# A change to a kernel

A Trainium2 kernel in Tile for eight cores. Each change is traced through the code before it is run; then its result is given, and at the end why.

## The inputs

From the reference program:

~~~python
kernel_name = 'mk_sandwich_d1_jaxref_r4_d6cbc8'
~~~

The reference program's inputs, by name, type and shape, before any split over the cores:

~~~text
L0_attn_x: bfloat16 [4, 1024, 256]
L0_attn_W_in: bfloat16 [512, 256]
L0_attn_conv_w: bfloat16 [256, 3]
L0_attn_W_x: bfloat16 [96, 256]
L0_attn_W_dt: bfloat16 [256, 64]
L0_attn_b_dt: bfloat16 [256]
L0_attn_A_log: bfloat16 [256, 16]
L0_attn_D_param: bfloat16 [256]
L0_attn_W_C: bfloat16 [256, 16]
L0_attn_W_out: bfloat16 [256, 256]
L0_ffn_gate_w: bfloat16 [8, 256]
L0_ffn_W1: bfloat16 [8, 256, 1024]
L0_ffn_b1: bfloat16 [8, 1024]
L0_ffn_W2: bfloat16 [8, 1024, 256]
L0_ffn_b2: bfloat16 [8, 256]
L0_ffn_sW1: bfloat16 [256, 1024]
L0_ffn_sb1: bfloat16 [1024]
L0_ffn_sW2: bfloat16 [1024, 256]
L0_ffn_sb2: bfloat16 [256]
~~~

## The kernel

This version passes the check below. Parts that the changes do not touch are left out, as marked.

~~~python
from concourse import mybir
import concourse.bass as bass
from concourse.replica_groups import get_hbm_peer, logical_to_physical_core_id
from concourse.kernels.custom_comms.operand import get_peer_info
from concourse.libnrt import PhysicalAddress
F32 = mybir.dt.float32
BF = mybir.dt.bfloat16
ALU = mybir.AluOpType
AF = mybir.ActivationFunctionType
POOL = mybir.EngineType.Pool
ENG = mybir.EngineType
T, D, N, R, H, F, E = 1024, 256, 16, 64, 256, 1024, 8
L = 512
NCH = T // L
HL = L // 2
TB = HL // 128
KS = 3
C = 96
EPS = 1e-5
DTEPS = 1e-5
def input_shard_spec():
    return {
        "L0_attn_x": (("core_a", "core_b"), None, None),
        "L0_attn_W_dt": ("hbm", None),
        "L0_attn_b_dt": ("hbm",),
        "L0_attn_A_log": ("hbm", None),
        "L0_attn_D_param": ("hbm",),
        "L0_attn_W_C": ("hbm", None),
    }
def rank_pa(arm, r):
    base = arm.logical - arm.logical % 8
    phys = logical_to_physical_core_id(base + r, arm.node_id_4)
    return PhysicalAddress.from_phys(phys % 128, node_id=arm.node_id_4)
def kernel(tc, ins, outs):
    nc = tc.nc
    from contextlib import ExitStack
    with ExitStack() as ctx:
        _body(ctx, tc, nc, ins, outs)
def _body(ctx, tc, nc, ins, outs):
    I = lambda n: ins["L0_attn_" + n]
    G = lambda n: ins["L0_ffn_" + n]
    V, S, P_, PE = nc.vector, nc.scalar, nc.gpsimd, nc.tensor
    cst = ctx.enter_context(tc.sbuf_pool(name="cst", bufs=1))
    drm = ctx.enter_context(tc.tile_pool(name="drm", bufs=1, space=bass.MemoryType.DRAM))
    wk = ctx.enter_context(tc.sbuf_pool(name="wk", bufs=2))
    ps = ctx.enter_context(tc.psum_pool(name="ps", bufs=1))
    def psum(tag, shape, dt=F32):
        return ps.tile(shape, dt, name=tag, tag=tag, bufs={"w": 4, "bx": 2, "ss": 1, "acc": 1}[tag])
    spid = nc.sync.partition_id()
    sh = spid % 2
    x = I("x")[0]
    xt = wk.tile([128, 8, D], BF, name="xt", tag="p4", bufs=4)
    xv = x.rearrange("(j p) d -> p j d", p=128)
    nc.sync.dma_start(out=xt[:, 0:3], in_=xv[:, 0:3])
    nc.scalar.dma_start(out=xt[:, 3:5], in_=xv[:, 3:5])
    win = cst.tile([128, 4, D], BF, name="win")
    Win = I("W_in")
    cw = cst.tile([128, 2, 3], BF, name="cw")
    wxd = cst.tile([64, D], BF, name="wxd")
    wxb = cst.tile([16, D], BF, name="wxb")
    wxc = cst.tile([16, D], BF, name="wxc")
    wdt = cst.tile([128, R], BF, name="wdt")
    wc = cst.tile([128, N], BF, name="wc")
    vec = cst.tile([128, 2], BF, name="vec")
    alog = cst.tile([128, N], BF, name="alog")
    gw = cst.tile([8, H], BF, name="gw")
    nc.sync.dma_start(out=cw[:], in_=I("conv_w").rearrange("(k p) j -> p k j", p=128))
    nc.scalar.dma_start(out=win[:], in_=Win.rearrange("(k p) d -> p k d", p=128))
    wout = cst.tile([128, 2, D], BF, name="wout")
    nc.scalar.dma_start(out=wout[:], in_=I("W_out").rearrange("(k p) d -> p k d", p=128))
    nc.scalar.dma_start(out=alog[:], in_=I("A_log")[:, :])
    nc.sync.dma_start(out=wdt[:], in_=I("W_dt")[:, :])
    nc.sync.dma_start(out=wc[:], in_=I("W_C")[:, :])
    nc.sync.dma_start(out=wxd[:], in_=I("W_x")[0:64, :])
    nc.scalar.dma_start(out=wxb[:], in_=I("W_x")[64:80, :])
    nc.sync.dma_start(out=wxc[:], in_=I("W_x")[80:96, :])
    nc.sync.dma_start(out=xt[:, 5:8], in_=xv[:, 5:8])
    nc.sync.dma_start(out=gw[:], in_=G("gate_w")[:, :])
    with nc.allow_non_contiguous_dma(reason="per-partition vectors"):
        nc.sync.dma_start(out=vec[:, 0:1], in_=I("b_dt")[:].rearrange("(p o) -> p o", o=1))
        nc.sync.dma_start(out=vec[:, 1:2], in_=I("D_param")[:].rearrange("(p o) -> p o", o=1))
    xres = cst.tile([128, NCH, TB, D], BF, name="xres")
    for c in range(NCH):
        nc.sync.dma_start(
            out=xres[:, c],
            in_=x[bass.ds(sh * HL + c * L, HL), :].rearrange("(j p) d -> p j d", p=128))
    yr = cst.tile([128, NCH, HL], BF, name="yr")
    b1 = cst.tile([8, E, 128], BF, name="b1")
    nc.sync.dma_start(out=b1[:], in_=G("b1").rearrange("e (k f) -> k e f", k=8))
    sb1 = cst.tile([8, 128], BF, name="sb1")
    nc.sync.dma_start(out=sb1[:], in_=G("sb1").rearrange("(k f) -> k f", k=8))
    b2 = cst.tile([8, H], BF, name="b2")
    nc.sync.dma_start(out=b2[0:8], in_=G("b2")[:, :])
    sb2 = cst.tile([1, H], BF, name="sb2")
    nc.sync.dma_start(out=sb2[:], in_=G("sb2").rearrange("(o f) -> o f", o=1))
    sw1 = cst.tile([128, 2, F], BF, name="sw1")
    nc.sync.dma_start(out=sw1[:], in_=G("sW1").rearrange("(k p) f -> p k f", p=128))
    sw2 = cst.tile([128, 8, H], BF, name="sw2")
    nc.sync.dma_start(out=sw2[:], in_=G("sW2").rearrange("(k p) f -> p k f", p=128))
    wpd = drm.tile([NCH, 2 * E, HL], BF, name="wpd")
    big = drm.tile([NCH, 128, 8, TB, D], BF, name="big")
    w1 = cst.tile([128, E, 2, F], BF, name="w1")
    w2 = cst.tile([128, E, 8, H], BF, name="w2")
    def load_experts(es, after=None):
        for e in es:
            for dst, src in ((w1[:, e], G("W1")[e].rearrange("(k p) f -> p k f", p=128)),
                             (w2[:, e], G("W2")[e].rearrange("(k p) f -> p k f", p=128))):
                d = nc.sync.dma_start(out=dst, in_=src)
                if after is not None:
                    tc.add_manual_dep(d.ins, after.ins.name,
                                      mybir.DependencyInfo(mybir.DependencyClass.Sync, mybir.DependencyReason.DATA),
                                      reason="keeps the queues free for the exchange")
    load_experts(range(4))
    ident = cst.tile([128, 128], BF, name="ident")
    xnT = wk.tile([128, 2, T + 2], BF, name="xnT", tag="xnT", bufs=1)
    mhalf = cst.tile([128, 8], F32, name="mhalf")
    cmx = cst.tile([1, NCH], mybir.dt.int32, name="cmx")
    one1 = cst.tile([128, 1], F32, name="one1")
    zr = cst.tile([1, 128], BF, name="zr")
    tri = cst.tile([128, 128], BF, name="tri")
    ones = cst.tile([128, 128], BF, name="ones")
    io = cst.tile([128, C], F32, name="io")
    iop = cst.tile([128, 1], F32, name="iop")
    iob = cst.tile([128, C], BF, name="iob")
    sl = cst.tile([128, N], BF, name="sl")
    mv = cst.tile([128, 8, 2], F32, name="mv")
    rs = cst.tile([128, 8], F32, name="rs")
    cwf = cst.tile([128, 2, 3], F32, name="cwf")
    dg = cst.tile([128, 2, 3, 128], BF, name="dg")
    wcv = wk.tile([128, 2, 2, 3, 128], BF, name="wcv", tag="Pm", bufs=1)
    wdtT = cst.tile([64, 128], BF, name="wdtT")
    wcT = cst.tile([16, 128], BF, name="wcT")
    wbg = cst.tile([128, 48], BF, name="wbg")
    wbT = wbg[:, 0:32].rearrange("p (k n) -> p k n", k=2)
    gT = wbg[:, 32:48].rearrange("p (k n) -> p k n", k=2)
    wdc = cst.tile([128, 2, 2, 128], BF, name="wdc")
    vecf = cst.tile([128, 2], F32, name="vecf")
    xs = cst.tile([128, 2, T], BF, name="xs")
    sp = cst.tile([128, T], F32, name="sp")
    sz = cst.tile([128, NCH, TB, D], BF, name="sz")
    wzT = cst.tile([128, 2, D], BF, name="wzT")
    woT = cst.tile([128, 2, D], BF, name="woT")
    gsn = cst.tile([128, 8], F32, name="gsn")
    bT = cst.tile([128, 72], F32, name="bT")
    sb1T = bT[:, 64:72]
    def ln_stats(in_ap, mv_ap):
        st = wk.tile([128, 6], F32, name="st", tag="st", bufs=8)
        V.bn_stats(out=st[:], in_=in_ap)
        V.bn_aggr(out=mv_ap, in_=st[:])
    def rstd(out_ap, var_ap, eps=EPS):
        w = out_ap.shape[1]
        ve = wk.tile([128, 8], F32, name="ve", tag="ve", bufs=4)
        P_.tensor_scalar(out=ve[:, 0:w], in0=var_ap, scalar1=eps, scalar2=None, op0=ALU.add)
        P_.tensor_tensor(out=out_ap, in0=ve[:, 0:w], in1=mhalf[:, 0:w], op=ALU.pow)
    def attn_xn(lo_, hi_):
        for j in range(lo_, hi_):
            V.tensor_scalar(out=xt[:, j], in0=xt[:, j], scalar1=mv[:, j, 0:1], scalar2=rs[:, j:j + 1],
                            op0=ALU.subtract, op1=ALU.mult)
    def attn_tr(lo_, hi_, copy=None):
        j = lo_
        while j < hi_:
            w = min(2, hi_ - j)
            pt = psum("w", [128, 2, 256])
            for hb in range(2):
                for i in range(w):
                    PE.matmul(pt[:, hb, i * 128:(i + 1) * 128], xt[:, j + i, hb * 128:(hb + 1) * 128], ident[:],
                              start=True, stop=True)
            (copy or S.copy)(xnT[:, :, 1 + j * 128:1 + (j + w) * 128], pt[:, :, 0:w * 128])
            j += w
    na = cst.tile([128, N], F32, name="na")
    nab = cst.tile([128, N], F32, name="nab")
    def xs_mm(pt, t0, w, k, lo_=0, hi_=6):
        for i in range(lo_, hi_):
            hb, j = i // 3, i % 3
            PE.matmul(pt, wcv[:, hb, k, j], xnT[:, hb, t0 + j:t0 + j + w], start=i == 0, stop=i == 5)
    def tanh_(pt, w=512):
        e_ = wk.tile([128, 512], F32, name="sil", tag="f2k", bufs=4)
        S.activation(e_[:, 0:w], pt, AF.Tanh)
        return e_[:, 0:w]
    def silu_mult(out, pt, e_):
        V.scalar_tensor_tensor(out=out, in0=e_, scalar=1.0, in1=pt, op0=ALU.add, op1=ALU.mult)
    def dt_mm(t0, w):
        pt = psum("w", [128, 512])
        for k in range(2):
            PE.matmul(pt[:, 0:w], wdc[:, k, 0], xs[:, k, t0:t0 + w], start=k == 0, stop=k == 1)
        return pt
    def sp_in(pt, w):
        m = wk.tile([128, 512], F32, name="spm", tag="f2k", bufs=4)
        V.tensor_scalar(out=m[:, 0:w], in0=pt[:, 0:w], scalar1=vecf[:, 0:1], scalar2=40.0, op0=ALU.add, op1=ALU.min)
        return m
    def sp_exp(m, w):
        S.activation(m[:, 0:w], m[:, 0:w], AF.Exp)
    def sp_ln(m, w):
        S.activation(m[:, 0:w], m[:, 0:w], AF.Ln, bias=one1[:])
    def sp_out(pt, m, t0, w):
        V.scalar_tensor_tensor(out=sp[:, t0:t0 + w], in0=pt[:, 0:w], scalar=vecf[:, 0:1], in1=m[:, 0:w], op0=ALU.add, op1=ALU.max)
    def tr_weight(src, dst, sc):
        pt = psum("w", [128, 512])
        for hb in range(2):
            for k in range(2):
                PE.matmul(pt[:, hb * 256 + k * 128:hb * 256 + (k + 1) * 128], src(k, hb), ident[:], start=True, stop=True)
        S.activation(dst[:], pt[:].rearrange("p (h e) -> p h e", h=2), AF.Copy, scale=sc)
    def z_mm(c):
        pt = psum("acc" if c else "w", [128, 512])
        for tb in range(TB):
            for hb in range(2):
                PE.matmul(pt[:, tb * 256:(tb + 1) * 256],
                          xnT[:, hb, bass.ds(ph * HL + (1 + c * L + tb * 128), 128)],
                          wzT[:, hb], start=hb == 0, stop=hb == 1)
        return pt
# ... lines 211 to 214 left out
    G_ = [(0, n, 0, L // 2) for n in range(KS)] + [(0, n, L // 2, L) for n in range(KS)]
    G_ += [(0, n, 0, L) for n in range(KS, N)]
    S1 = len(G_)
    G_ += [(1, n, 0, L) for n in range(N)]
    def exps(lo_, hi_):
        for s in range(lo_, hi_):
            c, n, a, b = G_[s]
            if a == 0:
                Ans[c, n] = wk.tile([128, L], F32, name="An", tag="An", bufs=16)
            S.activation(Ans[c, n][:, a:b], sp[:, c * L + a:c * L + b], AF.Exp, bias=nab[:, n:n + 1], scale=na[:, n:n + 1])
    def prep_b(c, a=0, b=L):
        pt = psum("w", [128, 512])
        for q in range(a // 128, b // 128):
            for k in range(2):
                PE.matmul(pt[:, q * 16:(q + 1) * 16], xs[:, k, c * L + q * 128:c * L + (q + 1) * 128], wbT[:, k],
                          start=k == 0, stop=k == 1)
        return pt
    def prep_b2(c, pt, a=0, b=L):
        if a == 0:
            Us[c, "bt"] = wk.tile([128, L // 128, N], BF, name="bt", tag="bt", bufs=2)
        Us[c, "btq"] = b
        q0, q1 = a // 128, b // 128
        V.tensor_copy(Us[c, "bt"][:, q0:q1], pt[:, q0 * 16:q1 * 16].rearrange("p (q n) -> p q n", n=N))
    def prep_u(c, a=0, b=L, ev=None):
        if a == 0:
            Us[c, "u"] = wk.tile([128, L], BF, name="u", tag="u", bufs=1)
            Us[c, "uT"] = wk.tile([128, L // 128, 128], BF, name="uT", tag="uT", bufs=2)
        u, uT = Us[c, "u"], Us[c, "uT"]
        V.scalar_tensor_tensor(out=u[:, a:b], in0=sp[:, c * L + a:c * L + b], scalar=DTEPS,
                               in1=xs[:, bass.ds(vh, 1), c * L + a:c * L + b].rearrange("p o t -> p (o t)"),
                               op0=ALU.add, op1=ALU.mult)
        pt = psum("w", [128, 512])
        for q in range(a // 128, b // 128):
            PE.matmul(pt[:, q * 128:(q + 1) * 128], u[:, q * 128:(q + 1) * 128], ident[:], start=True, stop=True)
        (ev or S.copy)(uT[:, a // 128:b // 128], pt[:, a:b].rearrange("p (q d) -> p q d", d=128))
    def prep_c(c):
        pt = psum("w", [128, 512])
        for k in range(2):
            PE.matmul(pt[:], wdc[:, k, 1], xs[:, k, c * L:(c + 1) * L], start=k == 0, stop=k == 1)
        cb = wk.tile([128, L], BF, name="cb", tag="cb", bufs=2)
        S.copy(cb[:], pt[:])
        Us[c, "cb"] = cb
    def diag(s):
        if ("dg", s) in Us or s >= len(G_):
            return
        c, n, a, b = G_[s]
        q0, q1 = a // 128, b // 128
        dgb = Us["dg", s] = wk.tile([128, L // 128, 128], BF, name="dgb", tag="dgb", bufs=4)
        P_.affine_select(out=dgb[:, q0:q1], in_=Us[c, "bt"][:, q0:q1, n:n + 1].to_broadcast([128, q1 - q0, 128]),
                         compare_op=ALU.is_equal, fill=0.0, base=0,
                         pattern=[[0, q1 - q0], [-1, 128]], channel_multiplier=1)
    def heat(pt, k):
        for _ in range(k):
            PE.matmul(pt[:], ident[:], xnT[:, 0, 0:512], start=True, stop=True)
    def bx_mm(s, hot=None):
        diag(s)
        c, n, a, b = G_[s]
        bx = Us["bx", s] = psum("bx", [128, L])
        heat(bx, 1 if hot is None else hot)
        for q in range(a // 128, b // 128):
            PE.matmul(bx[:, q * 128:(q + 1) * 128], Us[c, "uT"][:, q], Us["dg", s][:, q], start=True, stop=True)
    def ss_zero(ss):
        PE.matmul(ss[:], zr[:], ones[0:1, 0:1].to_broadcast([1, L]), start=True, stop=False)
    def scan_pe(s, ss, hot=None):
        c, n, a, b = G_[s]
        def acc():
            PE.matmul(ss[:, a:b], ident[:], Us.pop(("sn", s))[:, a:b], start=c == 1 and n == 0, stop=n == N - 1)
        if n == N - 1:
            acc()
        if s + 2 < len(G_):
            bx_mm(s + 2, hot)
        if n < N - 1:
            acc()
    def scan_dve(s):
        c, n, a, b = G_[s]
        sn = Us["sn", s] = wk.tile([128, L], BF, name="sn", tag="sn", bufs=3)
        Us["last"] = V.tensor_tensor_scan(out=sn[:, a:b], data0=Ans[c, n][:, a:b], data1=Us["bx", s][:, a:b],
                             initial=0.0 if c == 0 and a == 0 else sl[:, n:n + 1], op0=ALU.mult, op1=ALU.add)
        if c + 1 < NCH and b < L:
            P_.tensor_copy(sl[:, n:n + 1], sn[:, b - 1:b])
        if s + 3 < len(G_) and Us.get((G_[s + 3][0], "btq"), 0) >= G_[s + 3][3]:
            diag(s + 3)
        if c + 1 < NCH and b == L:
            P_.tensor_copy(sl[:, n:n + 1], sn[:, b - 1:b])
    def scan_y(c, ss):
        cb = Us[c, "cb"]
        y = wk.tile([128, 2, HL], BF, name="y", tag="y", bufs=2)
        for i, hh in ((0, 1 - vh), (1, vh)):
            t1 = wk.tile([128, HL], F32, name="t1", tag="f2k", bufs=4)
            V.tensor_tensor(out=t1[:], in0=ss[:, bass.ds(hh * HL, HL)], in1=cb[:, bass.ds(hh * HL, HL)], op=ALU.mult)
            V.scalar_tensor_tensor(out=y[:, i], in0=xs[:, bass.ds(vh, 1), bass.ds(hh * HL + c * L, HL)].rearrange("p o t -> p (o t)"),
                                   scalar=vecf[:, 1:2], in1=t1[:], op0=ALU.mult, op1=ALU.add)
            yield y
    def route(c, y, st):
        x1 = wk.tile([128, TB, H], F32, name="x1", tag="x1", bufs=2)
        hi = wk.tile([128, TB, H], BF, name="hi", tag="hi", bufs=2)
        xh = wk.tile([128, TB, H], BF, name="xh", tag="xh", bufs=1)
        lo = wk.tile([128, TB, H], BF, name="lo", tag="lo", bufs=1)
        gt = wk.tile([128, TB, H], F32, name="gt", tag="f2k", bufs=4)
        mv1 = wk.tile([128, 2, TB, 2], F32, name="mv1", tag="mv1", bufs=2)
        rs1 = wk.tile([128, 2, TB], F32, name="rs1", tag="rs1", bufs=2)
# ... lines 316 to 322 left out
        V.tensor_tensor(out=gt[:], in0=pt[:].rearrange("p (j d) -> p j d", j=TB), in1=sz[:, c], op=ALU.mult)
        for tb in range(TB):
            ln_stats(gt[:, tb], mv1[:, 0, tb])
        rstd(rs1[:, 0], mv1[:, 0, :, 1])
        yield "ln1"
        for tb in range(TB):
            V.tensor_scalar(out=gt[:, tb], in0=gt[:, tb], scalar1=mv1[:, 0, tb, 0:1], scalar2=rs1[:, 0, tb:tb + 1],
                            op0=ALU.subtract, op1=ALU.mult)
        V.tensor_tensor(out=xh[:], in0=gt[:], in1=xres[:, c], op=ALU.add)
        V.tensor_tensor(out=x1[:], in0=gt[:], in1=xres[:, c], op=ALU.add)
        xT = wk.tile([128, 2, 2, HL], BF, name="xT", tag="xT", bufs=1)
        def transp(src, dst, hot=0):
            pt = psum("w", [128, 512])
            if c == 0:
                heat(pt, hot)
            for hb in range(2):
                for tb in range(TB):
                    o = hb * HL + tb * 128
                    PE.matmul(pt[:, o:o + 128], src[:, tb, hb * 128:(hb + 1) * 128], ident[:], start=True, stop=True)
            S.copy(dst, pt[:].rearrange("p (k t) -> p k t", k=2))
        transp(xh, xT[:, 0], 6)
        V.tensor_tensor(out=lo[:], in0=x1[:], in1=xh[:], op=ALU.subtract)
        yield "xh"
        transp(lo, xT[:, 1], 1)
        for tb in range(TB):
            ln_stats(x1[:, tb], mv1[:, 1, tb])
        rstd(rs1[:, 1], mv1[:, 1, :, 1])
        yield "lo"
        pl = psum("w", [128, 512])
# ... lines 352 to 358 left out
        lg = wk.tile([128, TB, E], F32, name="lg", tag="lg", bufs=2)
# ... lines 360 to 362 left out
        m8 = wk.tile([128, TB, 8], F32, name="m8", tag="m8", bufs=2)
        i8 = wk.tile([128, TB, 8], mybir.dt.uint16, name="i8", tag="i8", bufs=2)
# ... lines 365 to 367 left out
        mk = wk.tile([128, 2, TB, E], F32, name="mk", tag="mk", bufs=2)
        mb = wk.tile([128, TB, E], BF, name="mb", tag="mb", bufs=2)
        V.tensor_tensor(out=mk[:], in0=io[:, 0:8].unsqueeze(1).unsqueeze(1).to_broadcast([128, 2, TB, E]),
                        in1=i8[:, :, 0:2].rearrange("p j k -> p k j").unsqueeze(3).to_broadcast([128, 2, TB, E]), op=ALU.is_equal)
        V.tensor_tensor(out=mb[:], in0=mk[:, 0], in1=mk[:, 1], op=ALU.add)
# ... lines 373 to 385 left out
        hT = wk.tile([128, 2, HL], BF, name="hT", tag="hT", bufs=2)
        transp(hi, hT[:], 0)
        st["hT"] = hT
        big_ = wk.tile([128, TB, E], F32, name="big_", tag="big_", bufs=2)
        V.tensor_scalar(out=big_[:], in0=mb[:], scalar1=-1024.0, scalar2=1024.0, op0=ALU.mult, op1=ALU.add)
        pos = wk.tile([128, TB, E], F32, name="pos", tag="pos", bufs=2)
        V.tensor_tensor(out=pos[:], in0=pp[:, 0:TB * 8].rearrange("p (j e) -> p j e", e=E), in1=big_[:], op=ALU.add)
        Pm = wk.tile([128, TB, E, C], BF, name="Pm", tag="Pm", bufs=1)
        wp = wk.tile([128, TB, 2, E], BF, name="wp", tag="wp", bufs=2)
        wtb, posb = wp[:, :, 0], wp[:, :, 1]
        V.tensor_copy(posb, pos[:])
        for hf in range(2):
            V.tensor_tensor(
                out=Pm[:, :, 4 * hf:4 * hf + 4], in0=iob[:].unsqueeze(1).unsqueeze(1).to_broadcast([128, TB, 4, C]),
                in1=posb[:, :, 4 * hf:4 * hf + 4].unsqueeze(3).to_broadcast([128, TB, 4, C]), op=ALU.is_equal)
        V.tensor_reduce(out=cmx[:, c:c + 1], in_=pp[0:1, TB * 8:TB * 8 + 8], op=ALU.max, axis=mybir.AxisListType.X)
        df = wk.tile([128, TB], F32, name="df", tag="df", bufs=2)
        V.tensor_tensor(out=df[:], in0=m8[:, :, 0], in1=m8[:, :, 1], op=ALU.subtract)
        V.tensor_tensor(out=df[:], in0=df[:], in1=rs1[:, 1], op=ALU.mult)
        th = wk.tile([128, TB], F32, name="th", tag="th", bufs=2)
        S.activation(th[:], df[:], AF.Tanh, scale=0.5)
        yield "th"
        wa = wk.tile([128, TB, 2], F32, name="wa", tag="wa", bufs=2)
        V.tensor_scalar(out=wa[:, :, 0], in0=th[:], scalar1=0.5, scalar2=0.5, op0=ALU.mult, op1=ALU.add)
        V.tensor_scalar(out=wa[:, :, 1], in0=th[:], scalar1=-0.5, scalar2=0.5, op0=ALU.mult, op1=ALU.add)
# ... lines 411 to 415 left out
        xg = wk.tile([128, 2, E, C], BF, name="xg", tag="xg", bufs=2)
# ... lines 417 to 425 left out
        wT = wk.tile([2 * E, HL], BF, name="wT", tag="wT", bufs=2)
        pt = psum("w", [128, 512])
        for tb in range(TB):
            PE.matmul(pt[0:2 * E, tb * 128:(tb + 1) * 128], wp[:, tb].rearrange("p k e -> p (k e)"), ident[:], start=True, stop=True)
        S.copy(wT[:], pt[0:2 * E, 0:HL])
        nc.sync.dma_start(out=wpd[c], in_=wT[:])
        pwb = [wk.tile([C, 2, 4, HL], BF, name="pwb", tag="p4", bufs=4) for _ in range(2)]
        for hf in range(2):
            src = wpd[c].rearrange("(k e) t -> k e t", k=2)[:, 4 * hf:4 * hf + 4].rearrange("k e t -> k (e t)")
            nc.sync.dma_start(out=pwb[hf][:].rearrange("p k e t -> p k (e t)"),
                              in_=src.unsqueeze(0).to_broadcast([C, 2, 4 * HL]))
        st.update(x1=x1, xg=xg, Pm=Pm, hi=hi, posb=posb, wtb=wtb, wtT=wT, pwb=pwb)
        yield "xg"
    def shared_units(c, st):
        u = []
        st["sg"] = sg = {}
        def w1u(f2):
            if f2 == 0:
                sg["t"] = wk.tile([128, 8, HL], BF, name="sg", tag="p4", bufs=4)
            pt = psum("w", [128, 512])
            for f in range(2):
                fb = 2 * f2 + f
                for hb in range(2):
                    PE.matmul(pt[:, f * HL:(f + 1) * HL], sw1[:, hb, fb * 128:(fb + 1) * 128], st["hT"][:, hb],
                              start=hb == 0, stop=hb == 1)
            for f in range(2):
                fb = 2 * f2 + f
                S.activation(sg["t"][:, fb], pt[:, f * HL:(f + 1) * HL], AF.Gelu, bias=sb1T[:, fb:fb + 1])
        def w2u(tb, fh):
            if tb == 0 and fh == 0:
                st["accp"] = psum("ss" if c else "acc", [128, TB, H])
                PE.matmul(st["accp"][:], ones[0:1, :], sb2[:].unsqueeze(1).to_broadcast([1, TB, H]), start=True, stop=False)
            for fb in range(4 * fh, 4 * fh + 4):
                PE.matmul(st["accp"][:, tb], sg["t"][:, fb, tb * 128:(tb + 1) * 128], sw2[:, fb], start=False, stop=False)
        return ([(0.55, lambda f2=f2: w1u(f2)) for f2 in range(4)], [(0.55, lambda tb=tb, fh=fh: w2u(tb, fh)) for tb in range(TB) for fh in range(2)])
    def expert_units(c, st):
        hgs, yss = {}, {}
        def b2m():
            for tb in range(TB):
                PE.matmul(st["accp"][:, tb], st["wtT"][0:E, tb * 128:(tb + 1) * 128], b2[:], start=False, stop=False)
        def smu(e):
            if e == 0:
                st["Sm"] = wk.tile([C, E, HL], BF, name="Sm", tag="p4", bufs=4)
            V.scalar_tensor_tensor(out=st["Sm"][:, e], in0=st["pwb"][e // 4][:, 1, e % 4], scalar=iop[0:C, 0:1], in1=st["pwb"][e // 4][:, 0, e % 4],
                                   op0=ALU.is_equal, op1=ALU.mult)
        def A(e, f4):
            if f4 == 0:
                hgs[e] = wk.tile([128, 8, C], BF, name="hg", tag="hg", bufs=2)
# ... lines 474 to 476 left out
            if pb:
                PE.matmul(pt[:, 0:4 * C], b1[:, e], ident[0:8, 4 * f4:4 * f4 + 4].unsqueeze(2).to_broadcast([8, 4, C]),
                          start=True, stop=False)
            for f in range(4):
# ... lines 481 to 487 left out
            if c == 0:
                for f in range(4):
                    q = e * 8 + 4 * f4 + f
                    S.activation(hg[:, 4 * f4 + f], pt[:, f * C:(f + 1) * C], AF.Gelu, bias=bT[:, q:q + 1])
                return
            hp = wk.tile([128, 4, C], F32, name="hp", tag="f2k", bufs=4)
# ... lines 494 to 496 left out
        pys = {}
        def B0(e):
            py = pys[e] = psum("w", [128, 512])
            for fb in range(4):
                PE.matmul(py[0:C, 0:H], hgs[e][:, fb], w2[:, e, fb], start=fb == 0, stop=False)
        def B(e):
            py = pys[e]
            for fb in range(4, 8):
                PE.matmul(py[0:C, 0:H], hgs[e][:, fb], w2[:, e, fb], start=False, stop=fb == 7)
            ys = yss[e] = wk.tile([C, H], BF, name="ys", tag="ys", bufs=2)
            S.copy(ys[:], py[0:C, 0:H])
        def Dm(e):
            for tb in range(TB):
                PE.matmul(st["accp"][:, tb], st["Sm"][:, e, tb * 128:(tb + 1) * 128], yss[e][:], start=False,
                          stop=e == E - 1 and tb == TB - 1)
        u = {}
        for e in range(E):
            u["A%d0" % e] = (0.45, lambda e=e: A(e, 0))
            u["A%d1" % e] = (0.45, lambda e=e: A(e, 1))
            u["b%d" % e] = (0.55, lambda e=e: B0(e))
            u["B%d" % e] = (0.55, lambda e=e: B(e))
            u["D%d" % e] = (0.3, lambda e=e: Dm(e))
            u["S%d" % e] = (0, lambda e=e: smu(e))
        u["b"] = (0.2, b2m)
        return u
    class Fill:
        def __init__(self):
            self.q = []
        def __call__(self, us):
            while self.q and us > 0.2:
                cost, fn = self.q.pop(0)
                fn()
                us -= cost
            return us
    def overflow(cnt, st):
        with tc.If(cnt > C, preferred_fallthrough_block=False):
            overflow_chunk(st)
    def overflow_chunk(st):
        with tc.For_i(0, E) as e:
            posr = wk.tile([128, TB], BF, name="posr", tag="posr", bufs=1)
            V.tensor_copy(posr[:].unsqueeze(2), st["posb"][:, :, bass.ds(e, 1)])
            with tc.For_i(1, -(-HL // C)) as r_:
                V.tensor_scalar(out=posr[:], in0=posr[:], scalar1=float(-C), scalar2=None, op0=ALU.add)
                Pr = wk.tile([128, TB, C], BF, name="Pr", tag="lo", bufs=1)
# ... lines 541 to 547 left out
                xr = wk.tile([128, 2, C], BF, name="xr", tag="xr", bufs=1)
                V.tensor_copy(xr[:], pt[:, 0:2 * C].rearrange("p (k c) -> p k c", k=2))
                pt = psum("w", [128, 512])
                for tb in range(TB):
                    PE.matmul(pt[0:C, tb * 128:(tb + 1) * 128], Pr[:, tb], ident[:], start=True, stop=True)
                for tb in range(TB):
                    PE.matmul(pt[0:C, HL:HL + 8], Pr[:, tb], st["wtb"][:, tb], start=tb == 0, stop=tb == TB - 1)
                Sr = wk.tile([C, HL], BF, name="Sr", tag="xh", bufs=1)
                wr = wk.tile([C, 8], F32, name="wr", tag="wr", bufs=1)
                V.tensor_copy(Sr[:], pt[0:C, 0:HL])
                V.tensor_copy(wr[:], pt[0:C, HL:HL + 8])
                wr1 = wk.tile([C, 1], F32, name="wr1", tag="wr1", bufs=1)
                V.tensor_copy(wr1[:], wr[:, bass.ds(e, 1)])
                hg = wk.tile([128, 8, C], BF, name="hgo", tag="hgo", bufs=1)
                for f4 in range(2):
                    pt = psum("w", [128, 512])
                    PE.matmul(pt[:, 0:4 * C], b1[:, bass.ds(e, 1)].rearrange("p o f -> p (o f)"),
                              ident[0:8, 4 * f4:4 * f4 + 4].unsqueeze(2).to_broadcast([8, 4, C]), start=True, stop=False)
                    for f in range(4):
                        fb = 4 * f4 + f
                        for hb in range(2):
                            PE.matmul(pt[:, f * C:(f + 1) * C],
                                      w1[:, bass.ds(e, 1), hb, fb * 128:(fb + 1) * 128].rearrange("p o f -> p (o f)"),
                                      xr[:, hb], start=False, stop=hb == 1 and f == 3)
                    S.activation(hg[:, 4 * f4:4 * f4 + 4], pt[:, 0:4 * C].rearrange("p (f c) -> p f c", f=4), AF.Gelu)
                py = psum("w", [128, 512])
                for fb in range(8):
                    PE.matmul(py[0:C, 0:H], hg[:, fb], w2[:, bass.ds(e, 1), fb].rearrange("p o f -> p (o f)"),
                              start=fb == 0, stop=fb == 7)
                ys = wk.tile([C, H], BF, name="yso", tag="u", bufs=1)
                S.activation(ys[:], py[0:C, 0:H], AF.Copy, scale=wr1[:])
                for tb in range(TB):
                    PE.matmul(st["accp"][:, tb], Sr[:, tb * 128:(tb + 1) * 128], ys[:], start=False, stop=False)
    def final(c, st):
        x1, acc = st["x1"], [st["accp"][:, tb] for tb in range(TB)]
        mv2 = wk.tile([128, TB, 2], F32, name="mv2", tag="mv2", bufs=2)
        rs2 = wk.tile([128, TB], F32, name="rs2", tag="rs2", bufs=2)
        ob = wk.tile([128, TB, H], BF, name="ob", tag="ob", bufs=2)
        of = wk.tile([128, TB, H], F32, name="of", tag="f2k", bufs=4)
        st["ob"] = ob
        for tb in range(TB):
            ln_stats(acc[tb], mv2[:, tb])
        rstd(rs2[:], mv2[:, :, 1])
        yield
        for tb in range(TB):
            V.tensor_scalar(out=of[:, tb], in0=acc[tb], scalar1=mv2[:, tb, 0:1], scalar2=rs2[:, tb:tb + 1],
                            op0=ALU.subtract, op1=ALU.mult)
            V.tensor_tensor(out=ob[:, tb], in0=of[:, tb], in1=x1[:, tb], op=ALU.add)
    def exchange(cc, send_y, send_o):
        for arm in tc.SwitchCoreId([POOL], n=128):
            r = arm.logical % 8
            h = r & 1
            if send_y is not None:
                c, y = send_y
                p = get_hbm_peer(arm.pa)
                cc.remote_dma(yr[:, c], y[:, 0], remote_sem=cc.sems[c], pid=p.peer_pid,
                              routing_id=p.peer_routing_id, dma_engine_mask=p.peer_dma_mask)
            if send_o is not None:
                c, ob = send_o
                sem = cc.sems[NCH + c]
                if r != 0:
                    p = get_peer_info(arm.pa, rank_pa(arm, 0))
                    cc.remote_dma(big[c, :, r], ob[:], remote_sem=sem, pid=p.peer_pid,
                                  routing_id=p.peer_routing_id, dma_engine_mask=p.peer_dma_mask)
                else:
                    tot = sum(bin(get_peer_info(rank_pa(arm, q), arm.pa).peer_dma_mask).count("1") for q in range(1, 8))
                    cc.wait_inc(sem, tot, acquire=[big[c, :, 1:]])
        if send_y is not None:
            cc.wait_inc(cc.sems[send_y[0]], 16, acquire=[yr[:, send_y[0]]])
    def final_last(c, st):
        x1, acc = st["x1"], [st["accp"][:, tb] for tb in range(TB)]
        mv2 = wk.tile([128, TB, 2], F32, name="mv2", tag="mv2", bufs=2)
        rs2 = wk.tile([128, TB], F32, name="rs2", tag="rs2", bufs=2)
        nb = wk.tile([128, 1], F32, name="nb", tag="nb", bufs=1)
        ob = st["ob"] = wk.tile([128, TB, H], BF, name="ob", tag="ob", bufs=2)
        of = wk.tile([128, TB, H], F32, name="of", tag="f2k", bufs=4)
        ln_stats(acc[0], mv2[:, 0])
        rstd(rs2[:, 0:1], mv2[:, 0:1, 1])
        ln_stats(acc[1], mv2[:, 1])
        rstd(rs2[:, 1:2], mv2[:, 1:2, 1])
        V.tensor_scalar(out=of[:, 0], in0=acc[0], scalar1=mv2[:, 0, 0:1], scalar2=rs2[:, 0:1], op0=ALU.subtract, op1=ALU.mult)
        V.tensor_tensor(out=ob[:, 0], in0=of[:, 0], in1=x1[:, 0], op=ALU.add)
        V.scalar_tensor_tensor(out=nb[:], in0=mv2[:, 1, 0:1], scalar=-1.0, in1=rs2[:, 1:2], op0=ALU.mult, op1=ALU.mult)
        S.activation(of[:, 1], acc[1], AF.Identity, bias=nb[:], scale=rs2[:, 1:2])
        yield
        V.tensor_tensor(out=ob[:, 1], in0=of[:, 1], in1=x1[:, 1], op=ALU.add)
    def send_block(cc, c, ob, tb):
        for arm in tc.SwitchCoreId([POOL], n=128):
            r = arm.logical % 8
            sem = cc.sems[NCH + c + tb]
            if r != 0:
                p = get_peer_info(arm.pa, rank_pa(arm, 0))
                cc.remote_dma(big[c, :, r, tb], ob[:, tb], remote_sem=sem, pid=p.peer_pid,
                              routing_id=p.peer_routing_id, dma_engine_mask=p.peer_dma_mask)
            else:
                tot = sum(bin(get_peer_info(rank_pa(arm, q), arm.pa).peer_dma_mask).count("1") for q in range(1, 8))
                cc.wait_inc(sem, tot, acquire=[big[c, :, 1:, tb]])
    def store_own(c, ob, tb):
        o = outs[0].rearrange("b (c h j p) d -> c j p b h d", c=NCH, h=2, p=128)[c, tb]
        with tc.If(spid == 0):
            nc.sync.dma_start(out=o[:, 0, 0], in_=ob[:, tb])
    def store_block(c, tb):
        o = outs[0].rearrange("b (c h j p) d -> c j p b h d", c=NCH, h=2, p=128)[c, tb]
        v = big[c, :, :, tb].rearrange("p (b h) d -> p b h d", h=2)
        with tc.If(spid == 0):
            nc.sync.dma_start(out=o[:, :, 1], in_=v[:, :, 1])
            nc.sync.dma_start(out=o[:, 1:4, 0], in_=v[:, 1:4, 0])
    def store(c, ob):
        o = outs[0].rearrange("b (c q p) d -> c p b q d", c=NCH, p=128)[c]
        with tc.If(spid == 0):
            nc.sync.dma_start(out=o[:, 0, 0:TB], in_=ob[:])
            nc.sync.dma_start(out=o[:, 0, TB:], in_=big[c, :, 1])
            for b in range(1, 4):
                nc.sync.dma_start(out=o[:, b], in_=big[c, :, 2 * b:2 * b + 2].rearrange("p h j d -> p (h j) d"))
    with tc.manual_schedule(engines={ENG.PE, ENG.Activation, ENG.DVE, ENG.Pool}):
        warm = wk.tile([128, 512], BF, name="warm", tag="y", bufs=2)
        V.memset(warm[:], 0.5)
        vh = nc.vector.partition_id() % 2
        ph = nc.tensor.partition_id() % 2
        wps = psum("acc", [128, 512])
        def warmup(k):
            for i in range(k):
                PE.matmul(wps[:], warm[:, 0:128], warm[:], start=True, stop=True)
        warmup(8)
        P_.memset(ident[:], 1.0)
        P_.affine_select(out=ident[:], in_=ident[:], compare_op=ALU.is_equal, fill=0.0, base=0,
                         pattern=[[-1, 128]], channel_multiplier=1)
        P_.memset(xnT[:, :, 0:1], 0.0)
        P_.memset(xnT[:, :, T + 1:T + 2], 0.0)
        P_.memset(mhalf[:], -0.5)
        P_.memset(one1[:], 1.0)
        P_.memset(zr[:], 0.0)
        P_.memset(ones[:], 1.0)
        P_.memset(tri[:], 1.0)
        P_.affine_select(out=tri[:], in_=tri[:], compare_op=ALU.is_gt, fill=0.0, base=0,
                         pattern=[[1, 128]], channel_multiplier=-1)
        P_.iota(io[:], [[1, C]], base=0, channel_multiplier=0, allow_small_or_imprecise_dtypes=True)
        P_.tensor_copy(iob[:], io[:])
        P_.iota(iop[:], [[0, 1]], base=0, channel_multiplier=1, allow_small_or_imprecise_dtypes=True)
        S.preload_act_table_set("exp_and_others")
        S.activation(na[:], alog[:], AF.Exp)
        for j in range(3):
            ln_stats(xt[:, j], mv[:, j])
        rstd(rs[:, 0:3], mv[:, 0:3, 1])
        for j in range(3, 5):
            ln_stats(xt[:, j], mv[:, j])
        rstd(rs[:, 3:5], mv[:, 3:5, 1])
        V.tensor_copy(cwf[:], cw[:])
        def wconv(k):
            for j in range(3):
                V.tensor_scalar(out=dg[:, k, j], in0=ident[:], scalar1=cwf[:, k, j:j + 1], scalar2=0.5, op0=ALU.mult, op1=ALU.mult)
        def wconv_mm(k):
            for hb in range(2):
                pt = psum("w", [128, 512])
                PE.matmul(pt[:, 0:384], win[:, k, hb * 128:(hb + 1) * 128], dg[:, k], start=True, stop=True)
                S.copy(wcv[:, hb, k], pt[:, 0:384].rearrange("p (j e) -> p j e", j=3))
        wconv(0)
        attn_xn(0, 3)
        wconv(1)
        attn_xn(3, 5)
        ptw = psum("ss", [128, 512])
        PE.matmul(ptw[0:64, 0:128], wdt[:], ident[:], start=True, stop=True)
        PE.matmul(ptw[0:16, 128:256], wc[:], ident[:], start=True, stop=True)
        S.copy(wdtT[:], ptw[0:64, 0:128])
        S.copy(wcT[:], ptw[0:16, 128:256])
        pz = psum("bx", [128, 512])
        for hb in range(2):
            for k in range(2):
                PE.matmul(pz[:, hb * 256 + k * 128:hb * 256 + (k + 1) * 128], win[:, 2 + k, hb * 128:(hb + 1) * 128], ident[:],
                          start=True, stop=True)
        wconv_mm(0)
        attn_tr(0, 2)
        attn_tr(2, 3)
        ptw = psum("ss", [128, 512])
        for k in range(2):
            PE.matmul(ptw[:, k * 256:k * 256 + 128], wxd[:, k * 128:(k + 1) * 128], wdtT[:], start=True, stop=True)
            PE.matmul(ptw[:, k * 256 + 128:k * 256 + 256], wxc[:, k * 128:(k + 1) * 128], wcT[:], start=True, stop=True)
        wconv_mm(1)
        ln_stats(xt[:, 5], mv[:, 5])
        attn_tr(3, 5, V.tensor_copy)
        S.copy(wdc[:], ptw[:].rearrange("p (k j d) -> p k j d", k=2, j=2))
        V.tensor_copy(vecf[:], vec[:])
        V.tensor_scalar(out=na[:], in0=na[:], scalar1=-1.0, scalar2=None, op0=ALU.mult)
        V.tensor_scalar(out=nab[:], in0=na[:], scalar1=DTEPS, scalar2=None, op0=ALU.mult)
        W2 = L // 2
        pa, ta = [], []
        def conv0(k, a):
            pa.append(psum("w", [128, 512]))
            xs_mm(pa[-1][:, 0:W2], a, W2, k)
            ta.append(tanh_(pa[-1][:, 0:W2], W2))
        def silu0(i):
            silu_mult(xs[:, i % 2, (i // 2) * W2:(i // 2 + 1) * W2], pa[i][:, 0:W2], ta[i])
        conv0(0, 0)
        silu0(0)
        conv0(1, 0)
        S.activation(wzT[:], pz[:].rearrange("p (h e) -> p h e", h=2), AF.Copy, scale=0.5)
        ln_stats(xt[:, 6], mv[:, 6])
        silu0(1)
        ptw = psum("acc", [128, 512])
        PE.matmul(ptw[:, 256:272], wxb[:, 0:128], ident[0:16, 0:16], start=True, stop=True)
        PE.matmul(ptw[:, 272:288], wxb[:, 128:256], ident[0:16, 0:16], start=True, stop=True)
        PE.matmul(ptw[:, 288:296], gw[:, 0:128], ident[0:8, 0:8], start=True, stop=True)
        PE.matmul(ptw[:, 296:304], gw[:, 128:256], ident[0:8, 0:8], start=True, stop=True)
        S.copy(wbg[:], ptw[:, 256:304])
        conv0(0, W2)
        ln_stats(xt[:, 7], mv[:, 7])
        rstd(rs[:, 5:8], mv[:, 5:8, 1])
        silu0(2)
        conv0(1, W2)
        S.preload_act_table_set("natural_log_exp_and_others")
        pda = dt_mm(0, W2)
        pb = prep_b(0, 0, W2)
# ... lines 760 to 772 left out
        def ex(k):
            exps(exps_q[0], exps_q[0] + k)
            exps_q[0] += k
        ss = psum("ss", [128, L])
        def hot(k):
            for _ in range(k):
                PE.matmul(ss[:], warm[:, 0:128], warm[:], start=True, stop=True)
# ... lines 780 to 801 left out
        cc = None
        for s in range(KS, S1):
            n = s - KS
            scan_dve(s)
# ... lines 806 to 814 left out
            if n == 6:
                S.preload_act_table_set("exp_and_others")
                e0 = tanh_(xs1[0][:])
                e1 = tanh_(xs1[1][:])
                ez0 = tanh_(ptz0[:])
                ex(KS + 14 - exps_q[0])
            if n == 9:
                silu_mult(xs[:, 0, L:2 * L], xs1[0][:], e0)
                silu_mult(xs[:, 1, L:2 * L], xs1[1][:], e1)
                ptd = dt_mm(L, L)
                S.preload_act_table_set("softplus")
                S.activation(sp[:, L:2 * L], ptd[:], AF.Softplus, bias=vecf[:, 0:1])
                S.preload_act_table_set("exp_and_others")
                ptb = prep_b(1)
                ex(S1 - exps_q[0])
            if n == 10:
                pt = psum("w", [128, 512])
                PE.matmul(pt[:, 64:72], sb1[:], ident[0:8, 0:8], start=True, stop=True)
                for e in range(E):
                    PE.matmul(pt[:, e * 8:(e + 1) * 8], b1[:, e], ident[0:8, 0:8], start=True, stop=True)
                for hb in range(2):
                    PE.matmul(pt[:, 72:80], ones[:], gT[:, hb], start=hb == 0, stop=hb == 1)
                S.copy(bT[:], pt[:, 0:72])
                S.activation(gsn[:], pt[:, 72:80], AF.Copy, scale=-1.0)
            if n == 11:
                silu_mult(sz[:, 0], ptz0[:].rearrange("p (j d) -> p j d", j=TB), ez0.rearrange("p (j d) -> p j d", j=TB))
                prep_b2(1, ptb)
                cc = ctx.enter_context(
                    tc.collective(replica_groups=[list(range(8))], shared_outs=[yr[:], big[:]], sems=2 * NCH + 1))
            if n == 12:
                prep_c(0)
            if n == 13:
                prep_u(1)
                tr_weight(lambda k, hb: wout[:, k, hb * 128:(hb + 1) * 128], woT, 1.0)
                ex(6)
        yg = scan_y(0, ss)
        y0 = next(yg)
        diag(S1 + 3)
        exchange(cc, (0, y0), None)
        next(yg)
        f0, f1 = {}, {}
        ss1 = psum("ss", [128, L])
        fill = Fill()
        pend = []
        nx = [0]
        def flush(hot=None):
            while pend:
                scan_pe(S1 + pend.pop(0), ss1, hot)
        def scans(k):
            for _ in range(k):
                if nx[0] < N:
                    scan_dve(S1 + nx[0])
                    pend.append(nx[0])
                    nx[0] += 1
        scans(1)
        load_experts(range(4, E), after=Us["last"])
        ex(6)
        nsc = {"proj": 0, "ln1": 1, "xh": 0, "lo": 1, "mb": 0, "th": 0, "pm": 0, "xg": 0}
        u0, u1 = expert_units(0, f0), expert_units(1, f1)
        sa0, sb0 = shared_units(0, f0)
        sa1, sb1_ = shared_units(1, f1)
        def pick(u, o):
            return [u[k] for k in o.split()]
        for lab in route(0, y0, f0):
            if lab == "xg":
                for _, fn in pick(u0, "A00 A01"):
                    fn()
            flush()
            if lab in ("ln1", "lo"):
                scans(1)
            if lab == "th":
                silu_mult(sz[:, 1], ptz1[:].rearrange("p (j d) -> p j d", j=TB), ez1.rearrange("p (j d) -> p j d", j=TB))
            if lab == "pm":
                scans(1)
            if lab == "xg":
                scans(1)
            if lab == "proj":
                ptz1 = z_mm(1)
            if lab == "xh":
                ex(2)
            if lab == "lo":
                ex(len(G_) - exps_q[0])
            if lab == "mb":
                S.preload_act_table_set("gelu_and_others")
                ez1 = tanh_(ptz1[:])
        rest = "S0 b0 B0 A20 A21 S1 S2 S3 b1 B1 D0"
        for e in range(3, E):
            rest += " A%d0 A%d1 b%d B%d D%d" % (e, e, e - 1, e - 1, e - 2)
        q0 = pick(u0, "A10 A11") + sa0 + pick(u0, "b0 B0 A20 A21 b1 B1") + sb0[0:1] + pick(u0, "A30")
        q0 += sb0[1:2] + pick(u0, "A31 S0 b2") + sb0[2:3] + pick(u0, "D0 B2 S1 A40") + sb0[3:4] + pick(u0, "A41 D1 S2 b3 B3 b D2 S3")
        for e in range(5, E):
            q0 += pick(u0, "A%d0 A%d1 b%d B%d D%d S%d" % (e, e, e - 1, e - 1, e - 2, e - 1))
        q0 += pick(u0, "S7")
        fill.q = q0 + pick(u0, "b7 B7") + sa1[0:1] + pick(u0, "D6") + sa1[1:2] + pick(u1, "A00 A01") + [(0, lambda: overflow(cnt0, f0))] + pick(u0, "D7") + sb1_[0:1]
        fill(0.9)
        flush(0)
        cr = 0
        while nx[0] < N:
            scans(1)
            cr = min(0.3, fill(0.62 + cr) or 0)
            flush(0)
            if nx[0] == 9:
                prep_c(1)
        cnt0 = nc.values_load(cmx[0:1, 0:1], min_val=0, max_val=HL)
        yg = scan_y(1, ss1)
        y1 = next(yg)
        exchange(cc, (1, y1), None)
        next(yg)
        fill(1.6)
        fl = {"proj": 0, "ln1": 4.8, "xh": 1.0, "lo": 2.4, "mb": 2.9, "th": 1.0, "pm": 0.8, "xg": 0}
        for lab in route(1, y1, f1):
            fill(fl[lab])
        fill(100)
        rest = ""
        for e in range(3, E):
            rest += " A%d0 A%d1 S%d b%d B%d D%d" % (e, e, e - 1, e - 1, e - 1, e - 2)
        fill.q = sa1[2:3] + pick(u1, "A10 A11") + sa1[3:4] + pick(u1, "b0 B0 A20 A21") + sb1_[1:2] + pick(u1, "b1 B1 S0 S1 b D0")
        cnts = []
        fill.q += [(0, lambda: cnts.append(nc.values_load(cmx[0:1, 1:2], min_val=0, max_val=HL)))]
        fill.q += sb1_[2:3] + pick(u1, rest + " S7 b7 B7 D6") + sb1_[3:4] + [(0, lambda: overflow(cnts[0], f1))] + pick(u1, "D7")
        fill(2.2)
        fin = final(0, f0)
        next(fin)
        fill(1.6)
        next(fin, None)
        exchange(cc, None, (0, f0["ob"]))
        fill(100)
        fin = final_last(1, f1)
        next(fin)
        send_block(cc, 1, f1["ob"], 0)
        for _ in fin:
            pass
    store(0, f0["ob"])
    with tc.manual_schedule(engines={ENG.SP, ENG.Pool}):
        store_own(1, f1["ob"], 0)
        store_own(1, f1["ob"], 1)
        send_block(cc, 1, f1["ob"], 1)
        store_block(1, 0)
        store_block(1, 1)
~~~

## The check

Each version is built for the chip and then run in the instruction-level simulator with its race detector on. The run must end, and the outputs must be finite and agree with the reference within bounds. A version can fail by a data race, a semaphore race, a deadlock, NaN or inf, wrong values, a read of memory that it has not written, or a refusal by the build. The simulator fills memory that was never written with NaN and refuses most reads of bytes that still belong to an earlier tile. Tile gives a tile its slot at its first write; tiles of one tag take their slots in the order in which the code first writes them, while other ready work may be reordered; a deadlock over slots is found when the kernel is built.

## Change 1, to the kernel above

~~~diff
--- before.py
+++ after.py
@@ -114,6 +114,7 @@
     ident = cst.tile([128, 128], BF, name="ident")
     xnT = wk.tile([128, 2, T + 2], BF, name="xnT", tag="xnT", bufs=1)
     mhalf = cst.tile([128, 8], F32, name="mhalf")
+    epst = cst.tile([128, 1], F32, name="epst")
     cmx = cst.tile([1, NCH], mybir.dt.int32, name="cmx")
     one1 = cst.tile([128, 1], F32, name="one1")
     zr = cst.tile([1, 128], BF, name="zr")
@@ -621,12 +622,15 @@
         nb = wk.tile([128, 1], F32, name="nb", tag="nb", bufs=1)
         ob = st["ob"] = wk.tile([128, TB, H], BF, name="ob", tag="ob", bufs=2)
         of = wk.tile([128, TB, H], F32, name="of", tag="f2k", bufs=4)
+        sd = wk.tile([128, TB], F32, name="sd", tag="sd", bufs=1)
         ln_stats(acc[0], mv2[:, 0])
-        rstd(rs2[:, 0:1], mv2[:, 0:1, 1])
+        S.activation(sd[:, 0:1], mv2[:, 0, 1:2], AF.Sqrt, bias=epst[:])
+        V.reciprocal(rs2[:, 0:1], sd[:, 0:1])
         ln_stats(acc[1], mv2[:, 1])
-        rstd(rs2[:, 1:2], mv2[:, 1:2, 1])
+        S.activation(sd[:, 1:2], mv2[:, 1, 1:2], AF.Sqrt, bias=epst[:])
         V.tensor_scalar(out=of[:, 0], in0=acc[0], scalar1=mv2[:, 0, 0:1], scalar2=rs2[:, 0:1], op0=ALU.subtract, op1=ALU.mult)
         V.tensor_tensor(out=ob[:, 0], in0=of[:, 0], in1=x1[:, 0], op=ALU.add)
+        V.reciprocal(rs2[:, 1:2], sd[:, 1:2])
         V.scalar_tensor_tensor(out=nb[:], in0=mv2[:, 1, 0:1], scalar=-1.0, in1=rs2[:, 1:2], op0=ALU.mult, op1=ALU.mult)
         S.activation(of[:, 1], acc[1], AF.Identity, bias=nb[:], scale=rs2[:, 1:2])
         yield
@@ -675,6 +679,7 @@
         P_.memset(xnT[:, :, 0:1], 0.0)
         P_.memset(xnT[:, :, T + 1:T + 2], 0.0)
         P_.memset(mhalf[:], -0.5)
+        P_.memset(epst[:], EPS)
         P_.memset(one1[:], 1.0)
         P_.memset(zr[:], 0.0)
         P_.memset(ones[:], 1.0)
@@ -905,7 +910,7 @@
         for e in range(5, E):
             q0 += pick(u0, "A%d0 A%d1 b%d B%d D%d S%d" % (e, e, e - 1, e - 1, e - 2, e - 1))
         q0 += pick(u0, "S7")
-        fill.q = q0 + pick(u0, "b7 B7") + sa1[0:1] + pick(u0, "D6") + sa1[1:2] + pick(u1, "A00 A01") + [(0, lambda: overflow(cnt0, f0))] + pick(u0, "D7") + sb1_[0:1]
+        fill.q = q0 + pick(u0, "b7 B7") + sa1[0:1] + pick(u0, "D6") + sa1[1:2] + pick(u1, "A00 A01") + sb1_[0:1]
         fill(0.9)
         flush(0)
         cr = 0
@@ -928,17 +933,22 @@
         rest = ""
         for e in range(3, E):
             rest += " A%d0 A%d1 S%d b%d B%d D%d" % (e, e, e - 1, e - 1, e - 1, e - 2)
-        fill.q = sa1[2:3] + pick(u1, "A10 A11") + sa1[3:4] + pick(u1, "b0 B0 A20 A21") + sb1_[1:2] + pick(u1, "b1 B1 S0 S1 b D0")
-        cnts = []
-        fill.q += [(0, lambda: cnts.append(nc.values_load(cmx[0:1, 1:2], min_val=0, max_val=HL)))]
-        fill.q += sb1_[2:3] + pick(u1, rest + " S7 b7 B7 D6") + sb1_[3:4] + [(0, lambda: overflow(cnts[0], f1))] + pick(u1, "D7")
-        fill(2.2)
+        cnt1 = nc.values_load(cmx[0:1, 1:2], min_val=0, max_val=HL)
+        def both():
+            overflow(cnt0, f0)
+            overflow(cnt1, f1)
+        fill.q = sa1[2:3] + pick(u1, "A10 A11") + sa1[3:4] + pick(u1, "b0") + [(0, both)] + pick(u0, "D7") + pick(u1, "S0 S1 B0")
+        fill(100)
+        fill.q = pick(u1, "A20 A21") + sb1_[1:2] + pick(u1, "b1 B1 b D0") + sb1_[2:3] + pick(u1, rest + " S7 b7 B7 D6") + sb1_[3:4]
+        fill.q += pick(u1, "D7")
+        fill(0.6)
         fin = final(0, f0)
         next(fin)
         fill(1.6)
         next(fin, None)
         exchange(cc, None, (0, f0["ob"]))
         fill(100)
+        S.preload_act_table_set("sqrt_and_others")
         fin = final_last(1, f1)
         next(fin)
         send_block(cc, 1, f1["ob"], 0)
~~~

### Trace

1. The diff, hunk by hunk.
 - Hunk 1: a new constant tile `epst`, [128,1] F32, pool `cst`.
 - Hunk 2, in `final_last`: a new tile `sd`, [128,TB] F32, tag `sd`, bufs=1. Two `rstd` calls (Pool) become `Sqrt` on ScalarE plus `V.reciprocal`; the second reciprocal sits after the block-0 output.
 - Hunk 3: `P_.memset(epst[:], EPS)`.
 - Hunk 4: the first long queue loses `overflow(cnt0, f0)` and chunk 0's `D7`.
 - Hunk 5: `cnt1` is loaded directly; `both()` runs the two overflows after chunk 1's `b0`, then chunk 0's `D7`, then `S0 S1 B0`. The remaining units are requeued. A preload of `sqrt_and_others` precedes `final_last`.

2. Who writes `epst`? `P_.memset(epst[:], EPS)` stands in the Pool prologue, over all 128 partitions. The only readers are the two `Sqrt` activations near the end, with `bias=epst[:]`, a [128,1] pointer operand. The write comes first in the trace and Tile orders the engines. No unwritten read here.

3. `sd`: column 0 is written by the first activation and read by `V.reciprocal(rs2[:, 0:1], sd[:, 0:1])`; column 1 likewise. Inputs `mv2[:, 0, 1:2]` and `mv2[:, 1, 1:2]` are the variance columns that `bn_aggr` writes, shape [128,1]. All operands are fp32 in SBUF, legal for both engines. `final_last` runs once, so one buffer is enough. Growth is 4 and 8 bytes per partition before padding; no space sum is needed.

4. Can ScalarE and VectorE wait on each other in a circle? VectorE order: stats 0, reciprocal 0 (needs sqrt 0), stats 1, tensor_scalar 0, add 0, reciprocal 1 (needs sqrt 1), `nb`. ScalarE order: sqrt 0 (needs stats 0), sqrt 1 (needs stats 1), Identity (needs `nb` and `rs2` column 1). Every wait points to an earlier instruction of the other list. No cycle.

5. Could the Identity read of `acc[1]` collide in the bank with a VectorE read? The Trainium skill's PSUM page makes reads by two engines of one bank and quadrant an error. VectorE's last read of this bank is `V.tensor_scalar(out=of[:, 0], in0=acc[0], ...)`, which precedes `nb` on VectorE, and the Identity needs `nb`; Tile also serializes same-bank accesses of two engines within a tile. The new `Sqrt` reads only SBUF. No collision.

6. Is the table set right? The preload follows `fill(100)`, which drains the queue, so the last Gelu is ahead of it on ScalarE. After it come Sqrt, Sqrt and Identity. The Trainium skill's ScalarE page says that the cheap functions, identity among them, appear in every set. Sqrt has a loose budget but was measured at 58 ULP, far below bf16 rounding of `ob`. The value 1/sqrt(var+eps) equals the former pow(-0.5).

7. Queue 1 by hand. It now ends `b7 B7, sa1[0], D6, sa1[1], A00 A01 (u1), sb1_[0]`. `sb1_[0]` is w2u(0,0): it opens `accp` of chunk 1 under tag `ss`, and reads `sg` blocks 0 to 3, which sa1[0] and sa1[1] write. The `ss` slot still belongs to `ss1` until `scan_y(1)`. Can `sb1_[0]` be emitted before that? Its position relative to `D7` only moves one unit forward. The 16 scan trips have 15 left or fewer (nx starts at 5: one before route, then ln1, lo, pm, xg), so 11 trips at 0.62 plus a carry of at most 0.3, after `fill(0.9)`. The queue ahead of `sb1_[0]` is over 20 us: the A units alone for u0 from A10 to A71 are 14 x 0.45 = 6.3, b and B 16 x 0.55 = 8.8, sa0 and sb0 8 x 0.55 = 4.4. The loop takes at most about 11 x 0.92 + 0.9 = 11, overshoot per call up to 0.35 bringing about 15. So `sb1_[0]` comes after the loop, and the remaining reads of `ss1` are in `scan_y(1, ss1)`, whose two halves are emitted before `fill(1.6)`. No slot inversion.

8. Is anything of chunk 0 lost while `overflow(cnt0, f0)` waits until after `route(1)`? Its printed reads are `posb` and `wtb` (tag `wp`, bufs=2), `accp` (tag `acc`), and `st` items; `hi` also has bufs=2. Route 1 takes the second slot of `wp` and of `hi`, so chunk 0's copies there stand. Lines of `overflow_chunk` and `route` are left out; the verdict rests on the printed ones. Tags `lo`, `xh` and `u` (bufs=1), reused by `Pr`, `Sr`, `ys`, have had their route-1 and `prep_u(1)` users traced before `both`.

9. Delayed `D7` of chunk 0 reads `ys[7]` and `Sm`. Tag `ys` has two slots: the next `ys` is chunk 1's `B0`, after `D7`. Tag `p4` has four: chunk 0 holds pwb, pwb, sg, Sm. Chunk 1's `sg` takes the slot freed after sb0[3], its two `pwb` follow S7, and `Sm` is first written at `S0`. Is the last one freed by then? The queue has `[(0, both)] + pick(u0, "D7") + pick(u1, "S0 S1 B0")`: `D7` goes first. Closed.

10. The open PSUM tile: `b0` of chunk 1 writes `py` with `start=fb == 0, stop=False`, then `both` runs, and `B0` finishes it. Could the overflows starve tag `w`? Four slots, one held by `py[0]`, so three remain. The printed loop body makes its `pt` tiles and `py` one after another, each read into SBUF before a later one is needed: `Sr`/`wr` from `pt`, `hg` from `pt`, `ys` from `py`. It needs one slot at a time. Slots come from a pool of free ones, so no wait on `py[0]` is forced. Could their `start=True` clear the bits of `py[0]`? The clear covers one 2 KiB bank, and live tiles never share a bank. The partial sum survives.

11. The accumulators inside `both`: chunk 0's `accp` was opened in sb0[0], chunk 1's in sb1_[0], both emitted by the earlier `fill(100)`. The overflow matmuls use `start=False, stop=False`, and `D7` of each chunk closes later. Only the order of additions changes.

12. Are all units of chunk 1 run once, in order? sa1[0]; sa1[1]; A0; sb1_[0]; sa1[2]; A1; sa1[3]; b0; S0 S1 B0; A2; sb1_[1] (sg blocks 4 to 7 now written); b1 B1; b; D0; sb1_[2]; then for e=3: A3 S2 b2 B2 D1, through e=7: A7 S6 b6 B6 D5; S7 b7 B7 D6; sb1_[3]; D7. `hg` has two slots: A2 follows B0, which frees hg[0]; A3 follows B1. Each D follows its S and B.

13. Counts: `cnt0` is loaded before; `cnt1` reads `cmx[0:1, 1:2]` after route 1's `tensor_reduce` writes it. `final(0, f0)` comes after `D7` of chunk 0, drained by `fill(100)`. Increments and waits in `exchange` and `send_block` are untouched, and keep their order.

14. Weighing. The riskiest new access is the half-summed `py[0]` kept open over both overflow loops; the loops' one-at-a-time need for tag `w`, with three other slots, closes it. Next is `Sm` of chunk 1, closed by `D7` ahead of `S0`. No fault was found, so the forecast is a pass, with some doubt over the left-out loop lines.

Verdict before the run: it passes the check (chance of passing: 83 in 100).

### Result

The version deadlocked.

~~~text
concourse.bass_interp.DeadlockException: Deadlock detected!
Tile w_2050 (needed by I-2020, BassTileConditionalBlock from kernel.py::533) is waiting for a slot of tag 'w' (without tag= or offset=, a tile's tag is its name) of pool 'ps' (bufs=4); only 1 of that tag's slots is held (by w_2015), but this control-flow block can't start until as many are free as its body uses.
If the tiles on a line above must be live at the same time, raise bufs= for their tag or give some of them another tag.
Core 0, ins I-2104, BassTileConditionalBlock from kernel.py::533 deadlocked waiting for instruction I-2036, BassTileBranchHintPlaceholder from kernel.py::539 to start in instruction I-2104
Core 0, ins I-2104, BassTileConditionalBlock from kernel.py::533 deadlocked waiting for instruction I-2049, InstTensorTensor from kernel.py::542 to start in instruction I-2104
Core 0, ins I-2104, BassTileConditionalBlock from kernel.py::533 deadlocked waiting for instruction I-2024, BassTileBranchHintPlaceholder from kernel.py::536 to start in instruction I-2104
Core 0, ins I-2104, BassTileConditionalBlock from kernel.py::533 deadlocked waiting for instruction I-2065, InstTensorCopy from kernel.py::559 to start in instruction I-2104
Core 0, ins I-2104, BassTileConditionalBlock from kernel.py::533 deadlocked waiting for instruction I-2040, BassTileBranchHintPlaceholder from kernel.py::539 to start in instruction I-2104
Core 0, ins I-2104, BassTileConditionalBlock from kernel.py::533 deadlocked waiting for instruction I-2034, InstTensorCopy from kernel.py::538 to start in instruction I-2104
Core 0, ins I-2104, BassTileConditionalBlock from kernel.py::533 deadlocked waiting for instruction I-2056, InstTensorCopy from kernel.py::550 to start in instruction I-2104
Core 0, ins I-2104, BassTileConditionalBlock from kernel.py::533 deadlocked waiting for instruction I-2025, BassTileBranchHintPlaceholder from kernels/tile_own_da4679af7
~~~

## Trying a fix

The message says that the conditional block at line 533 needs w_2050 and cannot start until as many slots of tag w are free as its body uses; w_2015 holds one of four. Step 10 asked about this tag but counted one tile at a time. The printed body writes four w tiles: the pt for Sr and wr, one pt per f4 trip, and py; the pt read into xr likely makes five. So the block wants all four slots. The change queued chunk 1's b0 before both: B0(0) opens py with stop=False, and only B(0) copies it out, after both. PE keeps program order, so neither can proceed. No py may be open at both. Moving b0 behind D7 supplies that and leaves B0 and S0 in place. No other printed unit spans both. The message is cut at its end.

~~~diff
--- before.py
+++ after.py
@@ -938,5 +938,5 @@
             overflow(cnt0, f0)
             overflow(cnt1, f1)
-        fill.q = sa1[2:3] + pick(u1, "A10 A11") + sa1[3:4] + pick(u1, "b0") + [(0, both)] + pick(u0, "D7") + pick(u1, "S0 S1 B0")
+        fill.q = sa1[2:3] + pick(u1, "A10 A11") + sa1[3:4] + [(0, both)] + pick(u0, "D7") + pick(u1, "b0 S0 S1 B0")
         fill(100)
         fill.q = pick(u1, "A20 A21") + sb1_[1:2] + pick(u1, "b1 B1 b D0") + sb1_[2:3] + pick(u1, rest + " S7 b7 B7 D6") + sb1_[3:4]
~~~

Before both, the remaining w tiles belong to A units and sa1 units, whose ScalarE or VectorE reads stand earlier in program order, so all four slots come free. b0 then opens py only after both blocks. The hg tiles of experts 0 and 1 stay live over the loops, but the overflow uses tag hgo. The ys and Sm orders are unchanged. What remains open is a fault hidden behind this build stop, such as two counts live at once or a left-out line; that weighs moderately. Chance of passing: 86 in 100.

The patched version passed the check.

The run confirms that moving only `b0` behind `both` removes the cycle; the patched version was not run on a chip. The patch cures the fault. It gives up the place of chunk 1's first four `w2` matmuls ahead of `both` and keeps the rest of the change. The likely fifth tile and the forecast's VectorE reads in chunk 1's `A` units guess at left-out lines. The printed queue offers another place to mend: with `B0` right behind `b0`, ahead of `both`, `py` would also be closed before the blocks. That order was not run.

## Why change 1 failed

The deciding rule comes from the message: the "control-flow block can't start until as many are free as its body uses". How that need is counted is not printed. The slots are thus needed before the block starts, not as its tiles come up inside.

Before the change no `py` was open at either block. `overflow(cnt0, f0)` stood behind `A00 A01`, with `B7` already run, and the other overflow stood behind `B7 D6` and `sb1_[3]`, which writes only `accp`.

On a chip. The build stops while the instructions are being ordered, so no program exists and nothing reaches a chip.

The trace in hindsight. Step 10 reached the right place and closed it wrongly. It saw `py[0]` open across `both`, then wrote "It needs one slot at a time" and "no wait on `py[0]` is forced". It assumed that a slot is claimed inside the loops as each tile comes. A Tile `If` is scheduled as a discrete unit, so outside work such as `B(0)` cannot be interleaved to free a slot.

Step 4 is right about ScalarE and VectorE in `final_last`, but it does not touch this block. For tag `w`, step 14 rested on step 10 alone and repeated its error in "the loops' one-at-a-time need".

Step 7 also overstates the loop. Negative remainders carry into `cr`, so the budget is 0.9 + 11 x 0.62 = 7.72 plus small overshoots, not 11 to 15. Its "only moves one unit forward" is wrong too: `sb1_[0]` stood right behind chunk 0's `D7` and now stands ahead of both overflows and of that `D7`. Its conclusion stands.

To carry over. When a change moves a Tile `If` or loop block, list the pool tiles still open at its entry and compare the body's tiles of each tag, at most the tag's `bufs`, less those first written before the block and so already holding a slot (here `accp`), with the free slots, because the block waits, before it starts, for that many free slots. A tile whose release comes after the block in a manual schedule closes a cycle if the block needs that tile's slot to reach its count.
